# A change to a kernel

A Trainium2 kernel in raw Bass. Each change is traced through the code before it is run; then its result is given, and at the end why.

## The inputs

The reference program's inputs, by name, type and shape:

~~~text
L0_attn_x: float32 [2, 1024, 128]
L0_attn_W_qkv: float32 [384, 128]
L0_attn_b_qkv: float32 [384]
L0_ffn_gate_w: float32 [8, 128]
L0_ffn_experts_gate_up: float32 [8, 352, 128]
L0_ffn_experts_down: float32 [8, 128, 176]
L0_ffn_shared_gate_w: float32 [352, 128]
L0_ffn_shared_up_w: float32 [352, 128]
L0_ffn_shared_down_w: float32 [128, 352]
L0_ffn_shared_expert_gate_w: float32 [1, 128]
L1_attn_wq: float32 [128, 128]
L1_attn_wk: float32 [128, 128]
L1_attn_wv: float32 [128, 128]
L1_attn_wo: float32 [128, 128]
L1_ffn_ln_g: float32 [128]
L1_ffn_ln_b: float32 [128]
L1_ffn_wq: float32 [128, 128]
L1_ffn_wk: float32 [128, 128]
L1_ffn_wv: float32 [128, 128]
L1_ffn_wo: float32 [128, 128]
L1_ffn_gate_w: float32 [8, 128]
L1_ffn_w1: float32 [8, 128, 512]
L1_ffn_b1: float32 [8, 512]
L1_ffn_w2: float32 [8, 512, 128]
L1_ffn_b2: float32 [8, 128]
L2_attn_Wq: float32 [128, 128]
L2_attn_Wk: float32 [128, 128]
L2_attn_Wv: float32 [128, 128]
L2_attn_Wo: float32 [128, 128]
L2_ffn_W_fc: float32 [512, 128]
L2_ffn_ln_w: float32 [512]
L2_ffn_ln_b: float32 [512]
L2_ffn_W_proj: float32 [128, 512]
L3_attn_q_w: float32 [128, 128]
L3_attn_q_b: float32 [128]
L3_attn_k_w: float32 [128, 128]
L3_attn_k_b: float32 [128]
L3_attn_v_w: float32 [128, 128]
L3_attn_v_b: float32 [128]
L3_attn_o_w: float32 [128, 128]
L3_attn_o_b: float32 [128]
L3_attn_ln1_w: float32 [128]
L3_attn_ln1_b: float32 [128]
L3_attn_ln2_w: float32 [128]
L3_attn_ln2_b: float32 [128]
L3_attn_dec_w: float32 [128, 16]
L3_attn_dec_b: float32 [16]
L3_attn_f1_w: float32 [128, 512]
L3_attn_f1_b: float32 [512]
L3_attn_f2_w: float32 [512, 128]
L3_attn_f2_b: float32 [128]
L3_ffn_w1: float32 [512, 128]
L3_ffn_b1: float32 [512]
L3_ffn_w2: float32 [128, 512]
L3_ffn_b2: float32 [128]
~~~

## The kernel

This version passes the check below. Parts that the changes do not touch are left out, as marked.

~~~python
import struct
from collections import namedtuple
from contextlib import ExitStack
import concourse.bass as bass
from concourse import mybir
F32 = mybir.dt.float32
BF16 = mybir.dt.bfloat16
ACT = mybir.ActivationFunctionType
ALU = mybir.AluOpType
AXX = mybir.AxisListType.X
P = 128
D = 128
BATCH, SEQ = 2, 1024
TOKENS = BATCH * SEQ
TILES = TOKENS // P
CHUNK = 512
CHUNKS = TOKENS // CHUNK
# ... lines 18 to 20 left out
GROUP = 4
# ... lines 22 to 38 left out
def Sems(nc, tag, names):
    names = names.split()
    return namedtuple("Sems", names)(*[nc.alloc_semaphore(name=f"{tag}_{n}") for n in names])
def macaron(nc, a, out):
    with ExitStack() as ctx:
        def sb(name, shape, dt=F32):
            return ctx.enter_context(nc.sbuf_tensor(name, shape, dt))[tuple([slice(None)] * len(shape))]
        def dram(name, shape, dt=F32):
            return nc.dram_tensor(name, shape, dt, kind="Internal").ap()
        def sems(tag, names):
            return Sems(nc, tag, names)
        ps = ctx.enter_context(nc.psum_tensor("ps", [P, 8, 512], F32))[:, :, :]
# ... lines 51 to 53 left out
        xn = sb("xn", [P, 2, TPC, D])
# ... lines 55 to 59 left out
        rstd = sb("rstd", [P, CHUNKS, TPC])
        rstd1 = sb("rstd1", [P, CHUNKS, TPC])
# ... lines 62 to 80 left out
        WEIGHTS = dict(a0=("wq0 wk0 wv0", "r0"), f1=("wqf wkf wvf wof", None),
# ... lines 82 to 84 left out
        def load_projections(sp, sem, tag):
            names, rope = WEIGHTS[tag]
            for k, name in enumerate(names.split()):
                sp.dma_start(wproj[:, WEIGHTS_AT[tag], k, :], a[name]).then_inc(sem, 16)
            if rope:
                sp.dma_start(wprs[:, 0, :], a[rope + "_wqs"]).then_inc(sem, 16)
                sp.dma_start(wprs[:, 1, :], a[rope + "_wks"]).then_inc(sem, 16)
# ... lines 92 to 117 left out
        boot = sems("boot", "const gsum gabs bsign bw vec pool stats rstd")
        def norm_stats(dve, s, t, src, g):
# ... lines 120 to 125 left out
            last.then_inc(s.stats, 1)
        def norm_apply(dve, s, src, dst, g):
            b = g % CHUNKS
            dve.wait_ge(s.rstd, g + 1)
# ... lines 130 to 133 left out
        def norm_chunk(dve, s, t, rows_of, ch, g0=0, k0=0):
            if ch == 0 and g0:
                norm_stats(dve, s, t, rows_of(0), g0)
            if ch == 0 and not g0:
                dve.sem_inc(s.stats, 1)
                dve.sem_inc(s.xn, 1)
# ... lines 140 to 144 left out
            if k >= 2:
                dve.wait_ge(s.tp, k - 1)
            norm_apply(dve, s, rows_of(ch), lambda n: xn[:, k % 2, n, :], g0 + ch).then_inc(s.xn, 1)
        def outer_apply(dve, s, ch):
            dve.wait_ge(s.rstd1, ch + 1)
# ... lines 150 to 160 left out
        def ahead_apply(dve, s, g, after, turned=CHUNKS):
            if after and turned:
                dve.wait_ge(s.tp, turned)
            if after:
                norm_apply(dve, s, x_rows(0), lambda n: xn[:, 0, n, :], g)
        def norm_gpsimd(pool, s, t, g, double=False):
            if g == 0:
                pool.sem_inc(s.rstd, 1)
                return
            rstd_gpsimd(pool, s, t, g, double)
        def rstd_gpsimd(pool, s, t, g, double=False):
            b = g % CHUNKS
            pool.wait_ge(s.stats, g + 1)
# ... lines 174 to 178 left out
            nc.gpsimd.tensor_tensor(rstd[:, b, :], var[:, b, :], neghalf[:, :], ALU.pow)\
                .then_inc(s.rstd, 1)
        def outer_gpsimd(pool, s, t, ch):
            t.settle(pool, nc.gpsimd.tensor_scalar(var1[:, ch, :], mv[:, ch, :, 1], EPS, None, ALU.add))
            nc.gpsimd.tensor_tensor(rstd1[:, ch, :], var1[:, ch, :], neghalf[:, :], ALU.pow)\
                .then_inc(s.rstd1, 1)
        def norm_tensor(pe, s, k, bank=TP):
            pe.wait_ge(s.xn, k + 1)
            if k:
                pe.wait_ge(s.xT, k)
# ... lines 189 to 191 left out
            last.then_inc(s.tp, 1)
# ... lines 193 to 198 left out
        def moe(tag, after):
# ... lines 200 to 215 left out
            s = sems(tag, "stats rstd xn tp xT vec pool gmm gcopy gtp shift gexp wts wtp wcopy ws "
# ... lines 217 to 237 left out
            def tensor(pe):
# ... lines 239 to 261 left out
                def back(ch):
                    pe.wait_ge(s.xT, CHUNKS)
# ... lines 264 to 270 left out
                def gate(ch):
                    pe.wait_ge(s.xT, ch + 1)
# ... lines 273 to 297 left out
                for n in range(N_HID + LAG):
                    if n < N_HID:
                        if n % ALL_HID == 0:
                            pe.wait_ge(s.xT, n // ALL_HID + 1)
# ... lines 302 to 319 left out
            def scalar(act):
                def copy_turned(ch):
                    act.wait_ge(s.tp, ch + 1)
                    nc.scalar.activation(xnT[:, ch * CHUNK:(ch + 1) * CHUNK], ps[:, TP, :], ACT.Copy)\
                        .then_inc(s.xT, 1)
                def copy_logits(ch):
                    act.wait_ge(s.gmm, ch + 1)
                    nc.scalar.activation(gT[0:9, ch * CHUNK:(ch + 1) * CHUNK], ps[0:9, Y_BANK, :],
                                         ACT.Copy).then_inc(s.gcopy, 1)
# ... lines 329 to 333 left out
                def copy_weights(ch):
# ... lines 335 to 337 left out
                    nc.scalar.activation(wT[0:9, ch % 2, :], ps[0:9, GATE, :], ACT.Copy)\
                        .then_inc(s.wcopy, 1)
                def copy_out(ch):
# ... lines 341 to 343 left out
                    nc.scalar.activation(yT[:, ch % 2, :], ps[:, Y_BANK, :], ACT.Copy)\
# ... lines 345 to 375 left out
            def vector(dve):
                t = Tally(s.vec)
                def gating(g):
# ... lines 379 to 387 left out
                    nc.vector.tensor_tensor(lg[:, r, 0:8], zp[:, :, 0:8],
                                            mx[:, r].unsqueeze(2).to_broadcast([P, m, 8]),
                                            ALU.subtract).then_inc(s.shift, 1)
# ... lines 391 to 455 left out
            return dict(sync=sync, tensor=tensor, scalar=scalar, gpsimd=gpsimd, vector=vector, sems=s)
# ... lines 457 to 460 left out
        def attention(tag, after, hd, full, rope, scale, double):
            heads = D // hd
            HG = heads // GROUP
            UNITS = BATCH * HG
            R = 9 * hd
            SIDES = 2 if R + 3 <= 64 else 1
            SLOTS = GROUP // SIDES
            MAX_ROW = P // SIDES - 3 if SIDES == 2 else 96
            rows4 = GROUP * hd
            def place_of(j):
                return P // SIDES * (j // SLOTS), j % SLOTS
# ... lines 472 to 474 left out
            def shifted_rows(op, j, cols):
                at, slot = place_of(j)
                return op[at:at + (MAX_ROW + 3 if SIDES == 2 else P), slot, cols]
            halves = []
            for qc in range(2):
                kbs = range(KB) if full else range(4 * qc + 4)
                halves.append([(qc, kb, 0 if full or kb < 4 * qc else (kb - 4 * qc) * P)
# ... lines 482 to 485 left out
            TURN_AT = ((2, 1), (2, 1)) if full else ((0, 3), (1, 1))
            ring = []
            for u in range(UNITS):
                for at, (qc, kb, _) in enumerate(steps):
                    for i in range(GROUP):
                        ring.append(("st", u * 4 * NS + 4 * at + i))
                        if (kb, i) == TURN_AT[qc] and 2 * u + 1 + qc < 2 * UNITS:
                            ring.append(("turn", 2 * u + 1 + qc))
# ... lines 494 to 496 left out
            def ring_free(eng, item):
# ... lines 498 to 500 left out
                kind, n = ring[g]
                if kind == "st":
                    eng.wait_ge(s.ex, n + 1 + 3)
                else:
# ... lines 505 to 510 stand in the diff
            wp = wproj[:, WEIGHTS_AT[tag]]
            if double:
                w1 = c(EXPERTS * FF)
                w2 = c(EXPERTS * FF)
            v_sb = c(UNITS * KB * rows4)
            v_un = v_sb.rearrange("p (u k r) -> p u k r", u=UNITS, k=KB)
            ops_at = c.at
            Qop = [c(SLOTS * SEQ, BF16).rearrange("p (j t) -> p j t", j=SLOTS) for _ in range(3)]
            Kop = [c(SLOTS * SEQ, BF16).rearrange("p (j t) -> p j t", j=SLOTS) for _ in range(3)]
# ... lines 520 to 525 stand in the diff
            mr = c(P)
# ... lines 527 to 548 stand in the diff
                if rope:
                    sp.dma_start(tab, a[rope + "_tab"]).then_inc(s.tab, 16)
                def load(u, par):
                    q, k = (w.rearrange("u a (d j) t -> u a d (j t)", j=GROUP) for w in (qs, ks))
                    for side in range(SIDES):
                        at, m = P // SIDES * side, SLOTS * SEQ
                        sp.dma_start(Qop[par][at:at + R],
                                     q.rearrange("u a d t -> u (a d) t")[u:u + 1, :,
                                                                         side * m:(side + 1) * m]
                                     .to_broadcast([3, 3 * hd, m])).then_inc(operands[par], 16)
                        for n in range(3):
                            sp.dma_start(Kop[par][at + 3 * n * hd:at + 3 * (n + 1) * hd],
                                         k[u:u + 1, n, :, side * m:(side + 1) * m]
                                         .to_broadcast([3, hd, m])).then_inc(operands[par], 16)
                def put_max(u, par, qc):
# ... lines 564 to 567 left out
                    for side in range(SIDES):
                        at = P // SIDES * side + MAX_ROW
                        sp.dma_start(Qop[par][at:at + 3, :, qc * CHUNK:(qc + 1) * CHUNK],
                                     mt[qc].rearrange("i (j t) -> i j t", j=GROUP)[
                                         :, side * SLOTS:(side + 1) * SLOTS, :])\
# ... lines 573 to 579 left out
                def unit(u, third, par, ahead2, ahead1):
                    put_max(u, par, 1)
                    if ahead2:
                        sp.wait_ge(s.st, u * 4 * NS + 1)
                        load(u + 2, (par + 2) % 3)
# ... lines 585 to 588 left out
                    if ahead1:
                        put_max(u + 1, (par + 1) % 3, 0)
# ... lines 591 to 596 left out
                def load_sums(ch):
                    b, half = divmod(ch, 2)
                    src = ot.rearrange("(b h d) t -> b h d t", b=BATCH, d=hd + 1)[b][
                        :, :, half * CHUNK:(half + 1) * CHUNK]
                    r = slice(ch * CHUNK, (ch + 1) * CHUNK)
# ... lines 602 to 620 stand in the diff
                store_cut(3)
                put_max(0, 0, 0)
                sp.wait_ge(s.kneg, 3)
# ... lines 624 to 631 stand in the diff
            def loops(unit):
                for u in range(UNITS):
                    unit(u, u // 3, u % 3, u + 2 < UNITS, u + 1 < UNITS)
            ST_ORDER = [0, 2, 1, 3] if SIDES == 2 else [0, 1, 2, 3]
            S_ORDER = [2, 0, 3, 1] if SIDES == 2 else [0, 1, 2, 3]
            def s_tasks(half):
                return [(j, qb) for qb in range(4) for j in S_ORDER]
            def proj_bank(ch, side):
                if rope:
                    return {1: 0, 2: 2}.get(2 * ch + side, PROJ)
                return (2 if ch == 1 else PROJ) + side
            def tensor(pe):
                def project(ch, side):
                    if side == 0:
                        pe.wait_ge(s.xT, ch + 1)
                    t = slice(ch * CHUNK, (ch + 1) * CHUNK)
                    n = 2 * ch + side
                    if rope:
                        bank = proj_bank(ch, side)
                        if n >= 3:
                            pe.wait_ge(s.rope, 1 if n == 3 else n)
# ... lines 653 to 655 left out
                    else:
                        if ch >= 2:
                            pe.wait_ge(s.rem1, 4 * (ch - 2) + side + 1)
                        last = nc.tensor.matmul(ps[:, proj_bank(ch, side), :], wp[:, side, :], xnT[:, t],
                                                start=True, stop=True)
                    last.then_inc(s.proj, 1)
# ... lines 662 to 669 left out
                def scores(u, par, half, k, piece=None):
                    j, qb = s_tasks(half)[k]
                    n_task = (u + 1) * 32 + 16 * half + k
                    if n_task >= 2 and piece in (None, 0):
                        pe.wait_ge(s.sread, n_task - 1)
                    q0 = half * CHUNK + qb * P
                    width = SEQ if full else q0 + P
                    b = S_SLOT + 2 * (k % 2)
                    at = ps[:, b:b + 2, :]
                    for k0 in range(0, width, CHUNK):
                        if piece not in (None, k0 // CHUNK):
                            continue
                        n = min(CHUNK, width - k0)
                        last = nc.tensor.matmul(at[:, k0 // CHUNK, 0:n],
                                                score_rows(Qop[par], j, slice(q0, q0 + P)),
                                                score_rows(Kop[par], j, slice(k0, k0 + n)), start=True,
                                                stop=full or k0 + n < width)
                    if not full:
# ... lines 688 to 696 left out
                def attend(u, vpar, at):
# ... lines 698 to 701 left out
                    if kb == 0:
                        pe.wait_ge(s.vx, u + 1)
                        pe.wait_ge(s.ocp, 2 * u + qc + 1)
                    for j in range(GROUP):
                        last = nc.tensor.matmul(ps[32 * j:32 * j + 32, O_BANK, off:CHUNK],
                                                vx[vpar][:, kb, j, :],
# ... lines 708 to 722 left out
                        last = nc.tensor.matmul(at, num[:, tn], wp[:, 3, :], start=True, stop=True)
                    if n == TPC - 1:
                        last.then_inc(s.y, 1)
                def unit(u, third, par, ahead2, ahead1):
                    for at, (qc, kb, off) in enumerate(steps):
# ... lines 728 to 734 stand in the diff
                            for k in range(per * kb, per * kb + per):
                                if SIDES == 2:
                                    todo += [(qc, k, 0), (qc, k, 1)]
                                else:
                                    todo.append((qc, k, None))
                        def run(task):
                            half, k, piece = task
                            scores(u, (par + 1) % 3, half, k, piece=piece)
                        for i, j in enumerate(ST_ORDER):
                            item = ("st", u * 4 * NS + 4 * at + i)
                            ring_free(pe, item)
                            nc.tensor.matmul(
                                ps[:, ring_bank(item), off:CHUNK],
                                shifted_rows(Kop[par], j, slice(kb * P, (kb + 1) * P)),
                                shifted_rows(Qop[par], j, slice(qc * CHUNK + off, (qc + 1) * CHUNK)),
# ... lines 750 to 754 left out
                            if (SIDES == 2 or i % 2) and todo:
# ... lines 756 to 758 left out
                        if at:
                            attend(u, par, at - 1)
                        elif u:
                            attend(u - 1, (par + 2) % 3, NS - 1)
                        if u == UNITS - 1 and 4 <= at < 4 + 2 * TPC:
                            out_project((at - 4) // TPC, (at - 4) % TPC)
                    if not ahead1:
                        attend(u, par, NS - 1)
                norm_tensor(pe, s, 0, TURNED)
                project(0, 0)
                project(0, 1)
                norm_tensor(pe, s, 1, TURNED)
                project_values(0)
                project(1, 0)
# ... lines 773 to 779 stand in the diff
                        project(2, k // 4)
                    if k == 6:
                        project_values(2)
                        norm_tensor(pe, s, 3, TURNED)
                    if k in (8, 10):
                        project(3, k // 10)
                    if k == 12:
# ... lines 787 to 792 stand in the diff
                pe.wait_ge(s.rem1, 2 * CHUNKS)
                loops(unit)
                for ch in range(2, CHUNKS):
                    for n in range(TPC):
                        out_project(ch, n)
                if double:
# ... lines 799 to 820 left out
                    pe.wait_ge(s.we, 32)
# ... lines 822 to 826 left out
            def scalar(act):
                act.sem_inc(s.ex, 3)
                act.sem_inc(s.ocp, 1)
                def copy_turned(ch):
                    act.wait_ge(s.tp, ch + 1)
                    t = slice(ch * CHUNK, (ch + 1) * CHUNK)
                    if double:
                        nc.scalar.activation(xnT[:, t], ps[:, TURNED, :], ACT.Identity,
                                             bias=col("ln_b"), scale=col("ln_g")).then_inc(s.xT, 1)
                    else:
                        nc.scalar.activation(xnT[:, t], ps[:, TURNED, :], ACT.Copy).then_inc(s.xT, 1)
                def head(ch):
                    for side in range(2):
                        sc = scale if side == 0 else 1.0
                        if rope:
                            act.wait_ge(s.rope, 2 * ch + side + 1)
                            src = rot[:, ch % 2, side, :]
# ... lines 844 to 857 stand in the diff
                    b, k0 = ch // 2, (ch % 2) * 4
                    for n in range(TPC):
                        last = nc.scalar.activation(
                            v_un[:, b * HG:(b + 1) * HG, k0 + n, :],
                            ps[:, VALUES, n * P:(n + 1) * P].rearrange("p (g r) -> p g r", g=HG), ACT.Copy)
# ... lines 863 to 873 left out
                nc.scalar.activation(mT[0:16, :], ps[0:16, S_SLOT, 0:P], ACT.Copy).then_inc(s.mcp, 1)
                def copy_max(hn):
                    act.wait_ge(s.mtp, hn + 1)
                    act.wait_ge(s.mps, hn)
                    nc.scalar.activation(mT[0:16, :], ps[0:16, ring_bank(("turn", hn)), 0:P], ACT.Copy)\
                        .then_inc(s.mcp, 1)
                def copy_out(u, qc):
                    act.wait_ge(s.av, u * NS + ends[qc] + 1 + 2)
                    act.wait_ge(sums_stored[qc], 64 * u + 1)
                    nc.scalar.activation(osb[:, qc, :], ps[:, O_BANK, :], ACT.Copy).then_inc(s.ocp, 1)
                def unit(u, third, par, ahead2, ahead1):
                    for at, (qc, kb, off) in enumerate(steps):
# ... lines 886 to 894 left out
                                copy_max(2 * u + 1 + qc)
                        if qc == 1 and kb == 0:
                            copy_out(u, 0)
                        if u and at == 0:
# ... lines 899 to 907 stand in the diff
                        for f in range(FT):
                            act.wait_ge(s.up, 4 * e + f + 1)
                            if e >= 2:
                                act.wait_ge(s.y, CHUNKS + e - 1)
                            nc.scalar.activation(hT2[:, e % 2, f, :], ps[:, 2 + f, 0:2 * P], ACT.Gelu,
                                                 bias=col("b1_l1", FT * e + f)).then_inc(s.gel, 1)
            if double:
                hT2 = hid2.rearrange("p (n f t) -> p n f t", n=2, f=FT)
            def gpsimd(pool):
# ... lines 917 to 924 stand in the diff
                def values(u, par):
                    nc.gpsimd.tensor_tensor(
                        vx[par][:, :, :, 0:hd],
                        v_sb[:, u * KB * rows4:(u + 1) * KB * rows4]
                        .rearrange("p (k j d) -> p k j d", k=KB, j=GROUP),
                        ones[:, 0:1].unsqueeze(2).unsqueeze(3).to_broadcast([P, KB, GROUP, hd]),
                        ALU.mult).then_inc(s.vx, 1)
                def cut_max(u, qc):
                    hn = 2 * u + qc
                    pool.wait_ge(s.mcp, hn + 1)
                    pool.wait_ge(max_placed[qc], 16 * SIDES * u + 1)
# ... lines 936 to 938 left out
                    t.settle(pool, nc.gpsimd.tensor_tensor(mr[0:16, :], mT[0:16, :], m[0],
                                                           ALU.subtract))
                    t.settle(pool, nc.gpsimd.tensor_tensor(m[1], mr[0:16, :], ones[0:16, :], ALU.mult))
                    nc.gpsimd.tensor_tensor(m[2], mr[0:16, :], m[1], ALU.subtract)\
# ... lines 943 to 958 left out
                pool.wait_ge(s.vset, 3)
# ... lines 960 to 967 left out
                def unit(u, third, par, ahead2, ahead1):
                    for at in diagonal:
# ... lines 970 to 972 left out
                        if at == 3 and ahead1:
                            pool.wait_ge(s.av, u * NS + 1 + 1)
                            values(u + 1, (par + 1) % 3)
                            cut_max(u + 1, 0)
                    if not diagonal:
                        if ahead1:
                            pool.wait_ge(s.av, u * NS + 1 + 1)
                            values(u + 1, (par + 1) % 3)
# ... lines 981 to 987 left out
            def vector(dve):
# ... lines 989 to 992 left out
                t = Tally(s.vec)
                def maxima(base, half, between={}):
                    for k, (j, qb) in enumerate(s_tasks(half)):
                        for part in between.get(k, ()):
                            part()
                        dve.wait_ge(s.s, base + 16 * half + k + 1)
                        b = S_SLOT + 2 * (k % 2)
                        width = SEQ if full else half * CHUNK + (qb + 1) * P
                        src = ps[:, b:b + 2, :].rearrange("p b t -> p (b t)")[:, 0:width]
                        nc.vector.tensor_reduce(mq[:, half, j * 4 + qb:j * 4 + qb + 1], src, AXX,
                                                ALU.max).then_inc(s.sread, 1)
                def rotate(ch, side):
# ... lines 1005 to 1007 left out
                    dve.wait_ge(s.proj, 2 * ch + side + 1)
                    if ch >= 2:
                        dve.wait_ge(s.cut2, 2 * (ch - 2) + side + 1)
                    nc.vector.tensor_tensor(rot[:, m, side, :], ps[:, bank, :], tab[:, 0, tt], ALU.mult)
                    t.settle(dve, nc.vector.tensor_tensor(
                        rem[:, m, side, :], ps[:, bank + 1, :], tab[:, 1, tt], ALU.mult))
                    nc.vector.tensor_tensor(rot[:, m, side, :], rot[:, m, side, :],
                                            rem[:, m, side, :], ALU.add).then_inc(s.rope, 1)
                def remainders(ch):
                    m = ch % 2
                    for side in range(2):
                        src = rot[:, m, side, :] if rope else ps[:, proj_bank(ch, side), :]
                        dve.wait_ge(s.cut0, 2 * ch + side + 1)
# ... lines 1021 to 1027 stand in the diff
                        rotate(ch, 0)
                        rotate(ch, 1)
                    remainders(ch)
                norm_chunk(dve, s, t, x_rows, 0)
                if rope:
                    dve.wait_ge(s.tab, 16)
                norm_chunk(dve, s, t, x_rows, 1)
                cutting(0)
                norm_chunk(dve, s, t, x_rows, 2)
                cutting(1)
                norm_chunk(dve, s, t, x_rows, 3)
                between = {7: [lambda: remainders(2)], 12: [lambda: remainders(3)]}
# ... lines 1040 to 1051 stand in the diff
                        maxima((u + 1) * 32, 1)
                loops(unit)
                def quotient(ch):
                    r = slice(ch * CHUNK, (ch + 1) * CHUNK)
                    dve.wait_ge(sums_loaded[ch], 32)
# ... lines 1057 to 1096 left out
            return dict(sync=sync, tensor=tensor, scalar=scalar, gpsimd=gpsimd, vector=vector, sems=s)
        hid2 = sb("hid2", [P, 2 * FT * 2 * P])
        def retention(tag, after):
            c = Carve()
            wp = wproj[:, WEIGHTS_AT[tag]]
            tab = c(2 * SEQ).rearrange("p (n t) -> p n t", n=2)
# ... lines 1103 to 1115 left out
            s = sems(tag, "tab stats rstd xn tp xT vec pool proj rope ktp ktc vps vcp qz st pm u sd "
                          "zero av oc y x")
            PER_BATCH = SEQ // P
# ... lines 1119 to 1123 left out
            def sync(sp):
                for dst, name in ((tab, "r0_tab"), (blocks, "same"), (one_of, "one_of"),
                                  (place, "place")):
                    sp.dma_start(dst, a[name]).then_inc(s.tab, 16)
            def tensor(pe):
                def turn_keys(ch):
                    pe.wait_ge(s.rope, 2 * ch + 2)
# ... lines 1131 to 1137 left out
                for ch in range(CHUNKS):
                    pe.wait_ge(s.xT, ch + 1)
                    t = slice(ch * CHUNK, (ch + 1) * CHUNK)
                    for side in range(2):
                        if side and ch + 1 < CHUNKS:
                            norm_tensor(pe, s, ch + 1)
                        if ch:
                            pe.wait_ge(s.rope, 2 * (ch - 1) + side + 1)
                        nc.tensor.matmul(ps[:, 1 + 2 * side, :], wp[:, side, :], xnT[:, t],
                                         start=True, stop=True)
                        nc.tensor.matmul(ps[:, 2 + 2 * side, :], wprs[:, side, :], xnT[:, t],
                                         start=True, stop=True).then_inc(s.proj, 1)
# ... lines 1150 to 1207 left out
                pe.wait_ge(s.rope, 2 * CHUNKS)
# ... lines 1209 to 1219 left out
            def scalar(act):
                def copy_turned(ch):
                    act.wait_ge(s.tp, ch + 1)
                    nc.scalar.activation(xnT[:, ch * CHUNK:(ch + 1) * CHUNK], ps[:, TP, :], ACT.Copy)\
                        .then_inc(s.xT, 1)
                copy_turned(0)
                act.wait_ge(s.tab, 64)
                for ch in range(CHUNKS):
# ... lines 1228 to 1231 left out
                    nc.scalar.activation(vt[:, tiles, :].rearrange("p n d -> p (n d)"), ps[:, 5, :],
                                         ACT.Copy).then_inc(s.vcp, 1)
                    act.wait_ge(s.ktp, ch + 1)
                    nc.scalar.activation(kt[:, tiles, :].rearrange("p n d -> p (n d)"), ps[:, 6, :],
                                         ACT.Copy).then_inc(s.ktc, 1)
                def single_heads(w):
                    ch, g = divmod(w, GROUP)
                    act.wait_ge(s.rope, 2 * ch + 1)
                    if w >= 3:
                        act.wait_ge(s.st, TPC * (w - 2))
                    for j in range(GROUP):
                        h = GROUP * g + j
                        last = nc.scalar.activation(qz[:, w % 3, j, :],
                                                    qT[:, ch * CHUNK:(ch + 1) * CHUNK], ACT.Identity,
                                                    bias=one_of[:, HEADS:HEADS + 1],
                                                    scale=one_of[:, h:h + 1])
# ... lines 1248 to 1250 left out
                for w in range(CHUNKS * GROUP):
# ... lines 1252 to 1254 left out
                    nc.scalar.activation(own[:, w % 8, :], ps[:, OWN[w % 2], :], ACT.Copy)\
# ... lines 1256 to 1264 left out
            def vector(dve):
                t = Tally(s.vec)
                norm_chunk(dve, s, t, x_rows, 0)
                for ch in range(CHUNKS):
# ... lines 1269 to 1271 left out
                    if ch == 0:
                        dve.wait_ge(s.tab, 64)
                    for side, dst, b in ((0, qT, ("b_q", "b_qs")), (1, kT, ("b_k", "b_ks"))):
                        r = slice(ch * CHUNK, (ch + 1) * CHUNK)
                        dve.wait_ge(s.proj, 2 * ch + side + 1)
                        nc.vector.scalar_tensor_tensor(dst[:, r], ps[:, 1 + 2 * side, :], col(b[0]),
                                                       tab[:, 0, tt], ALU.add, ALU.mult)
# ... lines 1279 to 1281 left out
                        nc.vector.tensor_tensor(dst[:, r], dst[:, r], tmp[:, side, :], ALU.add)\
                            .then_inc(s.rope, 1)
# ... lines 1284 to 1325 left out
            return dict(sync=sync, tensor=tensor, scalar=scalar, gpsimd=gpsimd, vector=vector, sems=s)
        def ternary_mlp(tag, after):
# ... lines 1328 to 1335 left out
            s = sems(tag, "stats rstd xn tp xT vec pool up gel st2 r2 hn htp hT y x")
            def tensor(pe):
# ... lines 1338 to 1361 left out
                for n in range(TILES + 3):
                    if n % TPC == 0 and n // TPC + 2 < CHUNKS:
                        norm_tensor(pe, s, n // TPC + 2)
                    if n < TILES:
                        pe.wait_ge(s.xT, n // TPC + 1)
# ... lines 1367 to 1371 left out
            def scalar(act):
                def copy_turned(ch):
                    act.wait_ge(s.tp, ch + 1)
                    nc.scalar.activation(xnT[:, ch * CHUNK:(ch + 1) * CHUNK], ps[:, TP, :], ACT.Copy)\
                        .then_inc(s.xT, 1)
                copy_turned(0)
                copy_turned(1)
                for n in range(TILES + 2):
# ... lines 1380 to 1387 left out
                    if n >= 2:
# ... lines 1389 to 1392 left out
                        for f in range(FT):
                            last = nc.scalar.activation(hT[:, k % 2, f * P:(f + 1) * P],
                                                        ps[:, 3 + k % 2, f * P:(f + 1) * P],
                                                        ACT.Identity, bias=col("l2_b", f),
                                                        scale=col("l2_w", f))
# ... lines 1398 to 1411 left out
            def vector(dve):
# ... lines 1413 to 1415 left out
                for n in range(TILES + 1):
# ... lines 1417 to 1423 left out
                    if n:
# ... lines 1425 to 1428 left out
                        nc.vector.tensor_scalar(hn[:, k, :], hh[:, k, :], m2[:, k, 0:1], r2[:, k:k + 1],
                                                ALU.subtract, ALU.mult).then_inc(s.hn, 1)
# ... lines 1431 to 1441 left out
            return dict(tensor=tensor, scalar=scalar, gpsimd=gpsimd, vector=vector, sems=s)
        def mlp_tensor(pe, s, w_in, w_out, b_row, hT):
# ... lines 1444 to 1462 left out
            for ch in range(CHUNKS + 1):
                if ch + 1 < CHUNKS:
                    norm_tensor(pe, s, ch + 1)
                if ch < CHUNKS:
                    pe.wait_ge(s.xT, ch + 1)
# ... lines 1468 to 1477 left out
        def binary_mlp(tag, after):
            c = Carve()
            hT = c(2 * FT * CHUNK).rearrange("p (n f t) -> p n f t", n=2, f=FT)
            s = sems(tag, "stats rstd xn tp xT vec pool up gel y x")
            def tensor(pe):
                mlp_tensor(pe, s, w3a, w3b, ROW_L3B2, hT)
            def scalar(act):
                for ch in range(CHUNKS + 1):
                    if ch < CHUNKS:
                        act.wait_ge(s.tp, ch + 1)
                        nc.scalar.activation(xnT[:, ch * CHUNK:(ch + 1) * CHUNK], ps[:, TP, :],
                                             ACT.Copy).then_inc(s.xT, 1)
# ... lines 1490 to 1512 left out
            return dict(tensor=tensor, scalar=scalar, gpsimd=gpsimd, vector=vector, sems=s)
        def lion(tag, after):
# ... lines 1515 to 1530 left out
            s = sems(tag, "w stats rstd rstd1 shift resid xn tp xT vec pool pj mn ex vps kv fw bw fq bq acc dn oT y r up gel x")
# ... lines 1532 to 1537 left out
            def tensor(pe):
                pe.wait_ge(s.w, NW)
                norm_tensor(pe, s, 0)
                for ch in range(CHUNKS):
                    pe.wait_ge(s.xT, ch + 1)
# ... lines 1543 to 1600 left out
                for ch in range(CHUNKS + 1):
                    if ch + 1 < CHUNKS:
                        norm_tensor(pe, s, CHUNKS + ch + 1)
                    if ch < CHUNKS:
                        pe.wait_ge(s.xT, CHUNKS + ch + 1)
# ... lines 1606 to 1624 left out
            def scalar(act):
                def copy_turned(k, gain, offset):
                    act.wait_ge(s.tp, k + 1)
                    t = slice(k % CHUNKS * CHUNK, (k % CHUNKS + 1) * CHUNK)
                    nc.scalar.activation(xnT[:, t], ps[:, TP, :], ACT.Identity, bias=col(offset),
                                         scale=col(gain)).then_inc(s.xT, 1)
# ... lines 1631 to 1660 left out
            def gpsimd(pool):
# ... lines 1662 to 1664 left out
                for ch in range(CHUNKS):
                    outer_gpsimd(pool, s, t, ch)
                    pool.wait_ge(s.rstd1, ch + 1)
# ... lines 1668 to 1683 left out
            def vector(dve):
# ... lines 1685 to 1705 left out
                def scans(n):
                    b, item = divmod(n, 9)
                    bb = slice(b * SEQ, (b + 1) * SEQ)
                    if item:
                        v = 8 * b + item - 1
                        src = ps[:, 2 * (v % 2):2 * (v % 2) + 2, :].rearrange("p b t -> p (b t)")
# ... lines 1712 to 1715 left out
                    else:
                        src = phk[:, bb]
# ... lines 1718 to 1769 left out
            return dict(sync=sync, tensor=tensor, scalar=scalar, gpsimd=gpsimd, vector=vector, sems=s)
# ... lines 1771 to 1858 left out
        last_sems = sems("final", "out")
# ... lines 1860 to 1863 left out
        def run(part, ahead=None):
# ... lines 1865 to 1883 left out
            nc.clear_and_free_semaphores(list(part["sems"]) + loaded)
            nc.all_engine_barrier()
        run(dict(sync=boot_sync, tensor=boot_tensor, scalar=boot_scalar, vector=boot_vector,
                 gpsimd=boot_gpsimd, sems=boot))
# ... lines 1888 to 1893 left out
        run(dict(sync=finish_sync, sems=last_sems))
# ... lines 1895 to 2009 left out
~~~

## The check

Each version is built for the chip and then run in the instruction-level simulator with its race detector on. The run must end, and the outputs must be finite and agree with the reference within bounds. A version can fail by a data race, a semaphore race, a deadlock, NaN or inf, wrong values, a read of memory that it has not written, or a refusal by the build. The simulator fills memory that was never written with NaN and refuses most reads of bytes that still belong to an earlier tile. The race detector takes semaphore waits and drains, with what follows from them, as order. Queue order serves between TensorE's matmuls and transposes, except in the row-tile case below; on another engine it does not order a compute instruction's write after an earlier compute instruction's read, whatever the distance. It also counts as data races, when nothing orders them, two engines on one PSUM bank and 32-partition quadrant, reads included; two matmuls from different row tiles of one tiling mode into one bank and quadrant; and two Pool instructions in which different Q7 cores both read or both write the same 16 partitions, the cores being counted from each operand's start partition. A wait on an engine's compute instruction covers its earlier compute instructions. Most reads of SBUF or PSUM bytes last written under another tensor's name are refused, padding included.

## Change 1, to the kernel above

~~~diff
--- before.py
+++ after.py
@@ -505,6 +505,8 @@
                     eng.wait_ge(s.mcp, n + 1)
             qs = dram(f"{tag}_q", [UNITS, 3, rows4, SEQ], BF16)
             ks = dram(f"{tag}_k", [UNITS, 3, rows4, SEQ], BF16)
+            q0 = dram(f"{tag}_q0", [9, rows4, SEQ], BF16)
+            k0 = dram(f"{tag}_k0", [9, rows4, SEQ], BF16)
             mt = dram(f"{tag}_m", [2, 3, GROUP * CHUNK], BF16)
             ot = dram(f"{tag}_o", [UNITS * GROUP * (hd + 1), SEQ])
             c = Carve()
@@ -520,6 +522,7 @@
             base = c.at
             pr = c(8 * CHUNK).rearrange("p (n t) -> p n t", n=8)
             vx = [c(KB * GROUP * 32).rearrange("p (k j c) -> p k j c", k=KB, j=GROUP) for _ in range(3)]
+            osb_at = c.at
             osb = c(2 * CHUNK).rearrange("p (n t) -> p n t", n=2)
             mq = c(2 * 16).rearrange("p (n m) -> p n m", n=2)
             mT = c(P)
@@ -527,22 +530,31 @@
             ms = c(2 * 3 * P, BF16).rearrange("p (n a t) -> p n a t", n=2, a=3)
             rot = c((4 if rope else 0) * CHUNK).rearrange("p (m n t) -> p m n t", m=2, n=2) if rope else None
             rem = c(4 * CHUNK).rearrange("p (m n t) -> p m n t", m=2, n=2)
-            cut = [[c(3 * CHUNK, BF16).rearrange("p (a t) -> p a t", a=3) for _ in range(2)]
-                   for _ in range(2)]
+            def cut_parts():
+                return c(3 * CHUNK, BF16).rearrange("p (a t) -> p a t", a=3)
+            cut = [[cut_parts(), cut_parts()], [cut_parts(), cut_parts()]]
+            late_q = cut_parts()
             c.at = base
             tab = c(2 * SEQ).rearrange("p (n t) -> p n t", n=2)
+            cut.append([cut_parts(), cut_parts()])
+            c.at = osb_at
+            cut.append([late_q, cut_parts()])
             num, den = xnT, hid2
-            s = sems(tag, "we tab stats rstd rstd1 xn tp xT vec pool proj rope cut0 rem1 cut1 cut2 qst0 kst0 qst1 kst1 "
+            s = sems(tag, "we tab stats rstd rstd1 xn tp xT vec pool proj rope cut0 rem1 cut1 cut2 qfirst kfirst qst0 kst0 qst1 kst1 opsA "
                           "vps vcp ops0 ops1 ops2 kneg vset vx s sread mtp mcp mps ml0 ml1 mst0 mst1 st ex msk "
                           "av ocp ost0 ost1 nl0 nl1 nl2 nl3 oT y x up gel tri")
             diagonal = [n for n, (qc, kb, _) in enumerate(steps) if not full and kb >= 4 * qc]
             cut_stored = ((s.qst0, s.kst0), (s.qst1, s.kst1))
             operands = (s.ops0, s.ops1, s.ops2)
+            def placed(u):
+                return 16 * (N_OPS * (u // 3 + 1) - (N_OPS - N_FIRST if u % 3 == 0 else 0))
             max_placed = (s.ml0, s.ml1)
             max_stored = (s.mst0, s.mst1)
             sums_stored = (s.ost0, s.ost1)
             sums_loaded = (s.nl0, s.nl1, s.nl2, s.nl3)
             N_OPS = 4 * SIDES
+            N_FIRST = 2 * SIDES
+            N_CUT = 16 * 2 * (HG if HG < 8 else 3)
             def words(op):
                 return op.rearrange("p j t -> p (j t)").bitcast(F32)
             def sync(sp):
@@ -602,19 +614,52 @@
                     sp.dma_start(num[:, r], src[:, 0:hd, :]).then_inc(sums_loaded[ch], 16)
                     sp.dma_start(den[:, r], src[:, hd:hd + 1, :].to_broadcast([heads, hd, CHUNK]))\
                         .then_inc(sums_loaded[ch], 16)
+                def store_first(ch):
+                    t0 = (ch % 2) * CHUNK
+                    sp.wait_ge(s.cut2, 2 * ch + 1)
+                    for x in range(3):
+                        sp.dma_start(q0[3 * x:3 * x + 3, :, t0:t0 + CHUNK].rearrange("y r t -> r y t"),
+                                     cut[ch][0][0:rows4, :, :]).then_inc(s.qfirst, 16)
+                    sp.wait_ge(s.cut2, 2 * ch + 2)
+                    for y in range(3):
+                        sp.dma_start(k0.rearrange("(x y) r t -> y r x t", x=3)[y][:, :, t0:t0 + CHUNK],
+                                     cut[ch][1][0:rows4, :, :]).then_inc(s.kfirst, 16)
+                def load_first(half, placed):
+                    t0 = half * CHUNK
+                    sp.wait_ge(s.qfirst, 48 * (half + 1))
+                    sp.wait_ge(s.kfirst, 48 * (half + 1))
+                    for side in range(SIDES):
+                        at = P // SIDES * side
+                        for src, op in ((q0, Qop[0]), (k0, Kop[0])):
+                            sp.dma_start(op[at:at + R, :, t0:t0 + CHUNK],
+                                         src.rearrange("c (d j) t -> (c d) j t", j=GROUP)[
+                                             :, side * SLOTS:(side + 1) * SLOTS, t0:t0 + CHUNK])\
+                                .then_inc(placed, 16)
                 def store_cut(ch):
                     b, t0 = ch // 2, (ch % 2) * CHUNK
                     for side, to in ((0, qs), (1, ks)):
                         sp.wait_ge(s.cut2, 2 * ch + side + 1)
-                        for part in range(3):
-                            sp.dma_start(to[b * HG:(b + 1) * HG, part, :, t0:t0 + CHUNK],
-                                         cut[ch % 2][side][:, part, :]).then_inc(cut_stored[b][side], 16)
-                store_cut(0)
+                        if HG < 8:
+                            for g in range(HG):
+                                sp.dma_start(to[b * HG + g, :, :, t0:t0 + CHUNK].rearrange("a r t -> r a t"),
+                                             cut[ch][side][g * rows4:(g + 1) * rows4, :, :])\
+                                    .then_inc(cut_stored[b][side], 16)
+                        else:
+                            for part in range(3):
+                                sp.dma_start(to[b * HG:(b + 1) * HG, part, :, t0:t0 + CHUNK],
+                                             cut[ch][side][:, part, :]).then_inc(cut_stored[b][side], 16)
+                store_first(0)
+                sp.wait_ge(s.kneg, 1)
+                load_first(0, s.opsA)
+                if not full:
+                    store_cut(0)
+                store_first(1)
+                load_first(1, s.ops0)
+                if full:
+                    store_cut(0)
                 store_cut(1)
-                sp.wait_ge(s.qst0, 16 * 3 * CHUNKS // BATCH)
-                sp.wait_ge(s.kst0, 16 * 3 * CHUNKS // BATCH)
-                sp.wait_ge(s.kneg, 1)
-                load(0, 0)
+                sp.wait_ge(s.qst0, N_CUT)
+                sp.wait_ge(s.kst0, N_CUT)
                 sp.wait_ge(s.kneg, 2)
                 load(1, 1)
                 store_cut(2)
@@ -624,8 +669,8 @@
                 if double:
                     sp.dma_start(w1, a["w1_1"]).then_inc(s.we, 16)
                     sp.dma_start(w2, a["w2_1"]).then_inc(s.we, 16)
-                sp.wait_ge(s.qst1, 16 * 3 * CHUNKS // BATCH)
-                sp.wait_ge(s.kst1, 16 * 3 * CHUNKS // BATCH)
+                sp.wait_ge(s.qst1, N_CUT)
+                sp.wait_ge(s.kst1, N_CUT)
                 loops(unit)
                 sp.wait_ge(s.ost1, 64 * UNITS + 1)
                 load_sums(3)
@@ -728,7 +773,7 @@
                         if kb == 0:
                             pe.wait_ge(max_placed[qc], 16 * SIDES * (u + 1) + 1)
                         if at == 0 and ahead1:
-                            pe.wait_ge(operands[(par + 1) % 3], 16 * N_OPS * (third + 1 + par // 2))
+                            pe.wait_ge(operands[(par + 1) % 3], placed(u + 1))
                         todo = []
                         if ahead1:
                             per = 16 // len(halves[qc])
@@ -773,7 +818,9 @@
                 project(1, 1)
                 norm_tensor(pe, s, 2, TURNED)
                 project_values(1)
-                pe.wait_ge(s.ops0, 16 * N_OPS)
+                pe.wait_ge(s.opsA, 16 * N_FIRST)
+                if full:
+                    pe.wait_ge(s.ops0, placed(0))
                 for k in range(16):
                     scores(-1, 0, 0, k)
                     if k in (3, 5):
@@ -787,6 +834,7 @@
                         project_values(3)
                 turn_max(0, S_SLOT)
                 pe.wait_ge(s.mcp, 1)
+                pe.wait_ge(s.ops0, placed(0))
                 for k in range(16):
                     scores(-1, 0, 1, k)
                 pe.wait_ge(s.vcp, CHUNKS)
@@ -844,14 +892,12 @@
                         else:
                             act.wait_ge(s.proj, 2 * ch + side + 1)
                             src = ps[:, proj_bank(ch, side), :]
-                        if ch >= 2:
-                            act.wait_ge(cut_stored[0][side], 16 * 3 * CHUNKS // BATCH)
-                        nc.scalar.activation(cut[ch % 2][side][:, 0, :], src, ACT.Copy, scale=sc)\
+                        nc.scalar.activation(cut[ch][side][:, 0, :], src, ACT.Copy, scale=sc)\
                             .then_inc(s.cut0, 1)
                 def middle(ch):
                     for side in range(2):
                         act.wait_ge(s.rem1, 2 * ch + side + 1)
-                        nc.scalar.activation(cut[ch % 2][side][:, 1, :], rem[:, ch % 2, side, :], ACT.Copy)\
+                        nc.scalar.activation(cut[ch][side][:, 1, :], rem[:, ch % 2, side, :], ACT.Copy)\
                             .then_inc(s.cut1, 1)
                 def copy_values(ch):
                     act.wait_ge(s.vps, ch + 1)
@@ -899,9 +945,8 @@
                             copy_out(u - 1, 1)
                     if not ahead1:
                         copy_out(u, 1)
-                act.wait_ge(s.qst1, 16 * 3 * CHUNKS // BATCH)
-                act.wait_ge(s.kst1, 16 * 3 * CHUNKS // BATCH)
-                act.wait_ge(s.cut2, 2 * CHUNKS)
+                act.wait_ge(s.qst1, N_CUT)
+                act.wait_ge(s.kst1, N_CUT)
                 loops(unit)
                 if double:
                     for e in range(EXPERTS):
@@ -917,8 +962,8 @@
                 def third_part(ch):
                     for side in range(2):
                         pool.wait_ge(s.cut1, 2 * ch + side + 1)
-                        nc.gpsimd.tensor_tensor(cut[ch % 2][side][:, 2, :], rem[:, ch % 2, side, :],
-                                                cut[ch % 2][side][:, 1, :], ALU.subtract).then_inc(s.cut2, 1)
+                        nc.gpsimd.tensor_tensor(cut[ch][side][:, 2, :], rem[:, ch % 2, side, :],
+                                                cut[ch][side][:, 1, :], ALU.subtract).then_inc(s.cut2, 1)
                 def preset(par):
                     nc.gpsimd.memset(words(Qop[par]), 0.0)
                     nc.gpsimd.memset(words(Kop[par]), MINUS_ONES).then_inc(s.kneg, 1)
@@ -1021,7 +1066,7 @@
                         if ch >= 2 and not rope:
                             dve.wait_ge(s.cut2, 2 * (ch - 2) + side + 1)
                         nc.vector.scalar_tensor_tensor(rem[:, m, side, :], src, scale if side == 0 else 1.0,
-                                                       cut[m][side][:, 0, :], ALU.mult,
+                                                       cut[ch][side][:, 0, :], ALU.mult,
                                                        ALU.subtract).then_inc(s.rem1, 1)
                 def cutting(ch):
                     if rope:
@@ -1040,12 +1085,10 @@
                 if rope:
                     between = {5: [lambda: rotate(2, 0)], 7: [lambda: rotate(2, 1), lambda: remainders(2)],
                                10: [lambda: rotate(3, 0)], 12: [lambda: rotate(3, 1), lambda: remainders(3)]}
+                for par in range(3):
+                    nc.vector.memset(vx[par], 1.0).then_inc(s.vset, 1)
                 maxima(0, 0, between)
                 maxima(0, 1)
-                dve.wait_ge(s.qst1, 16 * 3 * CHUNKS // BATCH)
-                dve.wait_ge(s.kst1, 16 * 3 * CHUNKS // BATCH)
-                for par in range(3):
-                    nc.vector.memset(vx[par], 1.0).then_inc(s.vset, 1)
                 def unit(u, third, par, ahead2, ahead1):
                     if ahead1:
                         maxima((u + 1) * 32, 0)
~~~

### Trace

1. The hunks, in order.
   - New DRAM `q0`, `k0` `[9, rows4, SEQ]`.
   - `osb_at` marks the start of `osb`.
   - `cut` grows from two to four chunks: `late_q` after the old four parts, `cut[2]` behind `tab`, `cut[3][1]` on `osb`.
   - New semaphores `qfirst`, `kfirst`, `opsA`; new `placed`, `N_FIRST`, `N_CUT`.
   - `sync`: `store_first` and `load_first` replace `load(0, 0)`, `store_cut` changes shape, and its waits become `N_CUT`.
   - `tensor`: operand waits use `opsA` and `placed`.
   - `scalar`, `gpsimd`, `vector`: `cut[ch % 2]` becomes `cut[ch]`. The stored-wait in `head`, the final `cut2` wait and the vector `qst1`/`kst1` waits go. The `vx` memsets move ahead of `maxima`.

2. Layout in fp32 words from `base`. `pr` is 0..4095 and the three `vx` are 4096..7167 (8·4·32 = 1024 each). `osb` is 7168..8191, then `mq` and the rest. One cut part is 1536 bf16, or 768 words. `tab` is 0..2047, so `cut[2]` is 2048..3583, inside `pr`. `cut[3][1]` is 7168..7935, inside `osb` and short of `mq`. `late_q` has its own 768 words past the old parts. No part touches `vx`, `rot`, `rem` or `tab`. Growth is 3 KiB per partition; `Carve`'s limit is left out, so the total cannot be formed.

3. Can `pr` or `osb` be written while `cut[2]` or `cut[3]` is still in use? `pr` is filled in the scalar `unit`, and `osb` by `copy_out` there. Both follow `act.wait_ge(s.qst1, N_CUT)` and the `kst1` wait. `store_cut` issues the last k store after `sp.wait_ge(s.cut2, 8)`, so a full `kst1` carries every Pool third part, and behind those `cut1`, `rem1`, `cut0` and `rope`. The reads of `tab` by `rotate(3, ·)` lie behind them too. The removed `cut2` wait of 8 is implied.

4. `N_CUT`. `R = 9 * hd` must fit the partitions. With hd = 4: SIDES 2, HG 8, rows4 16. With hd = 8: SIDES 1, HG 4, rows4 32. For HG 8 a chunk and side issue 3 DMAs, two chunks 6, total 96 = 16·2·3. For HG 4 it is 4 DMAs per chunk, total 128 = 16·2·4. The waits ask for exactly the totals.

5. `store_cut` shapes at HG 4: destination `to[b*HG+g]` as `[32, 3, 512]`, source `cut[ch][side][32g:32g+32, :, :]` as `[32, 3, 512]`. Element (r, a, t) goes to unit g, part a, row r, which is where the old form put it.

6. Values in `q0`, `k0`. The old Q load broadcasts (a d) three times, so operand block c = 3x + a holds part a. `q0[3x:3x+3]` receives parts 0..2, giving block 3x + y = part y. The old K load puts part n in blocks 3n..3n+2. `k0` viewed as `(x y)` at fixed y gets x = part, so block 3a + y is part a. Both agree. Unit 0 is rows 0:rows4 of batch 0, chunks 0 and 1, as stored.

7. `load_first`: the source `(c d) j t` merges legally, since the c stride is hd times the d stride. It has 9·hd = R rows, SLOTS slots and 512 columns, against `op[at:at+R, :, t0:t0+512]`. The waits are 48 for half 0 and 96 for half 1; `store_first` adds 48 to each semaphore per chunk, and chunk 1 is issued only after the wait of 48. DRAM writes are complete before the reads, as the Trainium skill's DMA page asks: only the full increment means landed. The memset of par 0 is ordered by `kneg` ≥ 1, which sits on the later K memset.

8. Counts for operands. Each half makes 2·SIDES DMAs = `N_FIRST`. `opsA` reaches 16·N_FIRST. `placed(0)` = 16·(N_OPS − N_OPS + N_FIRST) = 16·N_FIRST. `placed(1)` = 16·N_OPS. `placed(3)` = 16·(N_OPS + N_FIRST), matching `ops0` after `load(3, 0)`. For u = 2, `third + 1 + par // 2` gave 2 and `placed(3)` takes u // 3 + 1 = 2, less the missing first half. The last unit follows the same rule. `load_first`'s parameter `placed` shadows the function only locally.

9. Does TensorE read columns before they land? In the non-full case half 0 has width q0 + 128 ≤ 512, only columns 0..511, covered by `opsA`. The DMA of columns 512..1023 may run beside it on disjoint bytes. In the full case K spans 1024 columns, and `if full: pe.wait_ge(s.ops0, placed(0))` precedes. Half 1 waits `ops0` again. Covered in both forms.

10. Could queues wait in a circle? SP waits `cut2` 1, 2, `kneg` 1, then `cut2` 3, 4. Those need projections 0 and 1 only, all issued before the first score. `store_cut(2)` needs `cut2` 5, which rests on scores at k = 0..6; these need `opsA`, and `ops0` in the full form, both issued by SP earlier. Pool's order between presets and third parts is left out, but the printed functions there do not wait on SP. Dropping the `head` wait only loosens matters. No circle appears.

11. Reuse after removing the stored-wait in `head`: each `cut[ch]` is now written once in the phase. `rot` and `rem` have their own guards, `cut2` 2(ch−2)+side+1, unchanged. Non-rope PSUM banks remain guarded by `rem1`.

12. The early `vx` memset: words 4096..7167 meet neither `tab` nor `cut[2]`, so the removed `qst1`/`kst1` waits protected nothing there. Vector's remaining writes in loops go to `mq`, outside every cut part. Pool still waits `vset` 3 before `values`. Could `values(0, 0)` now outrun the copy into `v_sb`? Its guard would be in lines 960 to 967, which are left out; the old `vset` did not visibly carry `vcp` either. The question stays with unseen lines and is no finding.

13. The names `q0` and `k0` are rebound locally in `scores` and `copy_values` only, in other functions, so `store_first` sees the DRAM tensors. Three more semaphores join 54 in this phase, below the 256 that the Trainium skill's overview gives for one core, of which some are reserved; each phase frees its own.

14. Weighing: no fault is met in the printed lines. The riskiest new access is `cut[2]` and `cut[3][1]` lying under `pr` and `osb`; the scalar waits on `qst1` and `kst1` at `N_CUT` close it. The residue is the arena size and the Pool's unseen guard on `v_sb`. The forecast is a pass.

Verdict before the run: it passes the check (chance of passing: 79 in 100).

### Result

The version failed with a data race.

~~~text
PsumBankConflict: PSUM bank conflict (core 0): PE WRITE(ps) and the earlier DVE READ(ps) both use PSUM bank 2, partitions 0-31, and nothing orders them: the earlier instruction is DVE instruction #1263 and engine PE is only synchronized with DVE instructions through #1262.
Prior Instruction I-18387 : DVE TensorTensor wait:S[a1_proj]>=3 out=[dt.float32@arena_set+24224:[[31744, 128], [1, 512]]] in=[dt.float32@ps_set+1024:[[4096, 128], [1, 512]], dt.float32@arena_set+14848:[[31744, 128], [1, 512]]] op=AluOpType.mult 
Current Instruction I-14609 :  PE Matmult out=[dt.float32@ps_set+1024:[[4096, 128], [1, 128]]] in=[dt.bfloat16@arena_set+17408:[[63488, 96], [1, 128]], dt.bfloat16@arena_set+5120:[[63488, 96], [1, 128]]] start_tensor_calc=True stop_tensor_calc=False tile_size=(128, 128) tile_position=(0, 0) 
~~~

## Trying a fix

The message sets a PE Matmult, which writes 128 columns of PSUM bank 2, against DVE #1263, which reads bank 2 after a1_proj >= 3. That count is 2 * ch + side + 1 for `rotate(1, 0)`, and `proj_bank(1, 0)` is 2 under rope. The writer is a masked score of `scores(-1, 0, 0, k)`: 96 rows, stop False. Its first two tasks have no `sread` wait. Formerly `pe.wait_ge(s.ops0, 16 * N_OPS)` stood first; its loads followed `store_cut(1)`, hence `cut2` 4, `rem1` 4 and `rope` 4. The change put `pe.wait_ge(s.opsA, 16 * N_FIRST)` there, which carries only `cut2` 2, chunk 0. The full form still gets chunk 1 through `ops0`. PE needs the release of banks 2 and 3. `rem1` 4 supplies it with and without rope and keeps the early half-load.

~~~diff
--- before.py
+++ after.py
@@ -820,4 +820,5 @@
                 project_values(1)
                 pe.wait_ge(s.opsA, 16 * N_FIRST)
+                pe.wait_ge(s.rem1, 4)
                 if full:
                     pe.wait_ge(s.ops0, placed(0))
~~~

`rem1` 4 follows both rotations and both scalar `cut0` copies of chunk 1, so every reader of banks 2 and 3 is behind PE's first score. `cutting(1)` needs only projections already issued, before `maxima`, so no circle arises. Later `rem1` increments come from DVE in order after the counted four. No space is added. The remaining risk is a second fault that the old full operand wait hid in left-out lines, or the arena total; a pass is more likely. Chance of passing: 82 in 100.

The patched version passed the check.

The run confirms that `rem1` 4 closes the race (not run on a chip). It cures the fault, but under rope waits past `rotate(1, 0)`, also for `rotate(1, 1)` and both remainders, which is more order than banks 2 and 3 need there. The half-loads stay. The forecast's "every reader of banks 2 and 3 is behind PE's first score" holds in the sense that those chunk 1 reads now come before it. "needs only projections already issued" is false: `remainders(1)` also waits for `cut0`.

## Why change 1 failed

The deciding rule is the stated check's: two engines on one PSUM bank and quadrant need an order, whatever operands the writer waits for. Before the change, the wait for `ops0` at 16 * N_OPS gave that order as a by-product, since the loads behind it followed the stores of both chunks.

A chip can be harmed (not run): the score may overwrite a projection before it is read, and the Trainium skill's PSUM page says colliding reads return wrong data.

The trace in hindsight. Step 9 is right about the operands but stops too early. It asked only whether they had landed, and never asked what the replaced wait had protected in the score's output bank. Step 11 came near it with "Non-rope PSUM banks remain guarded by `rem1`", but left the rope banks out. That guard also stands under `if ch >= 2` and orders projections, not scores.

The printed code shows the risk. `return {1: 0, 2: 2}.get(2 * ch + side, PROJ)` puts chunk 1's q projection in bank 2, and its rotation also reads bank 3. Scores take four of the eight banks from `S_SLOT`. Following `opsA` back through `load_first(0, s.opsA)` and `store_first(0)` ends at chunk 0. The value of `S_SLOT` is not printed; the message confirms the overlap.

Step 14 therefore ranked the wrong access as riskiest, and its "no fault is met in the printed lines" and its forecast of a pass are false. The counts in steps 4, 8 and 13 recount correctly.

To carry over. When a wait for loaded operands is replaced by one that rests on fewer chunks, trace the old wait back through every engine and check which accesses, reads of the consumer's PSUM output banks included, it ordered before the consumer's own, not only whether the operands have landed.
